# A change to a kernel

A Trainium2 kernel in raw Bass. Each change is traced through the code before it is run; then its result is given, and at the end why.

## The inputs

From the reference program:

~~~python
kernel_name = 'mk_vit_tower_cls_d1_tok_img1024_r4_cc322e'
~~~

The reference program's inputs, by name, type and shape:

~~~text
x: float32 [8, 256, 256, 1]
cls_tok: float32 [1, 1, 256]
L0_tok_Wa: float32 [1024, 1]
L0_tok_ba: float32 [1]
L0_tok_Wd1: float32 [3072, 3]
L0_tok_bd1: float32 [3]
L0_tok_Wd2: float32 [12288, 3]
L0_tok_bd2: float32 [3]
L0_tok_Wd3: float32 [49152, 3]
L0_tok_bd3: float32 [3]
L0_attn_proj: float32 [16, 16, 64]
L0_attn_w_qkv: float32 [768, 256]
L0_attn_w_out: float32 [256, 256]
L0_attn_b_out: float32 [256]
L0_attn_gamma: float32 [256]
L0_attn_beta: float32 [256]
L0_attn_w1: float32 [1024, 256]
L0_attn_b1: float32 [1024]
L0_attn_w2: float32 [256, 1024]
L0_attn_b2: float32 [256]
L0_ffn_rw1: float32 [256, 1024]
L0_ffn_rb1: float32 [1024]
L0_ffn_rw2: float32 [1024, 8]
L0_ffn_rb2: float32 [8]
L0_ffn_w1: float32 [8, 256, 1024]
L0_ffn_b1: float32 [8, 1024]
L0_ffn_w2: float32 [8, 1024, 256]
L0_ffn_b2: float32 [8, 256]
~~~

## The kernel

This version passes the check below. Parts that the changes do not touch are left out, as marked.

~~~python
from contextlib import ExitStack
import concourse.bass as bass
from concourse import mybir
F32 = mybir.dt.float32
U32 = mybir.dt.uint32
I32 = mybir.dt.int32
ACT = mybir.ActivationFunctionType
ALU = mybir.AluOpType
AX_X = mybir.AxisListType.X
P = 128
B, IMG = 8, 256
D = IMG
SEQ = IMG + 1
HEADS, HD, FEAT = 16, 16, 64
PAIRS = HEADS // 2
HID = 4 * D
E = 8
KD = D // P
KH = HID // P
T = 2
EPS_LN, EPS_ATTN = 1e-5, 1e-8
TOKENS = B * SEQ
STRIPS = P // B
ROWS = IMG // STRIPS
REGION = 18 * P
MOE_TILES = (2 * TOKENS + E * (P - 1)) // P
PAY = D + 1 + E
VA = HD + 1
PW = 2 * VA
EXPERT = KD * HID + KH * D
LOW_LOADED = 16 * 2 * (E - 2)
ALL_LOADED = 16 * 2 * E
TURNED_FIRST = 4
ROUTING_LINKS = 17
class Chain:
    def __init__(self, eng, sem):
        self.eng, self.sem, self.n, self.base = eng, sem, 0, 0
    def link(self, ins):
        self.n += 1
        ins.then_inc(self.sem, 1)
        self.eng.wait_ge(self.sem, self.base + self.n)
    def loop(self, count, links, body):
        n = self.n
        with self.eng.Fori(0, count) as it:
            self.base = it * links
            body(it)
        assert self.n - n == links, (self.n - n, links)
        self.n, self.base = n + count * links, 0
def apart(eng, passed):
    eng.sem_inc(passed, 1)
def after(eng, sem, value):
    if not isinstance(value, int) or value > 0:
        eng.wait_ge(sem, value)
def build(nc, t):
    xs_d = nc.dram_tensor("routed_rows", (E * REGION + P, PAY), F32, kind="Internal").ap()
    pads_d = nc.dram_tensor("pad_rows", (P + B, PAY), F32, kind="Internal").ap()
    sums = t["out"].rearrange("b q n -> (b q) n")
    with ExitStack() as ctx:
        def sb(name, shape, dt=F32):
            return ctx.enter_context(nc.sbuf_tensor(name, shape, dt))
        def sem(name):
            return ctx.enter_context(nc.semaphore(name))
# ... lines 63 to 68 left out
        def cut(tensor, width):
            a = cut_at[0]
            cut_at[0] += width
            assert cut_at[0] <= tensor.shape[1], (cut_at[0], tensor.shape)
            return tensor[:, a:a + width]
        def at(tensor):
            cut_at[0] = tensor
# ... lines 76 to 81 left out
        projbd = cut(dense, KD * 8 * FEAT).rearrange("p (k n) -> p k n", k=KD)
# ... lines 83 to 108 left out
        kf = [cut(arena, T * HEADS * FEAT).rearrange("p (t c n) -> p t c n", t=T, c=KD) for _ in range(2)]
# ... lines 110 to 112 left out
        qT = [cut(arena, KD * IMG).rearrange("p (k n) -> p k n", k=KD) for _ in range(2)]
        kT = [cut(arena, KD * IMG).rearrange("p (k n) -> p k n", k=KD) for _ in range(2)]
        va = [cut(arena, T * HEADS * VA).rearrange("p (t h d) -> p t h d", t=T, h=HEADS) for _ in range(2)]
        qf = [cut(arena, PAIRS * IMG).rearrange("p (m n) -> p m n", m=PAIRS) for _ in range(2)]
# ... lines 117 to 127 left out
        lin = [cut(arena, 512) for _ in range(4)]
# ... lines 129 to 145 left out
        same = cut(small, P)
        before = cut(small, P)
# ... lines 148 to 207 left out
        bank = [ctx.enter_context(nc.psum_tensor(f"bank{i}", [P, 512], F32)) for i in range(8)]
        psT, psL, psF, psKV, psAT = bank[0], bank[1:3], bank[3:5], bank[5], bank[6:8]
# ... lines 210 to 265 left out
        f_ps = sem("f_ps")
        f_neg = sem("f_neg")
        f_read = sem("f_read")
        f_exp = sem("f_exp")
        f_sum = sem("f_sum")
# ... lines 271 to 320 left out
        def vector(name):
            return t[name].rearrange("(o n) -> o n", o=1)
        def each_image(ap):
            return ap.rearrange("s (o n) -> o s n", o=1).to_broadcast([B, STRIPS, ap.shape[1]])
        smalls = [(gamma_bc, vector("L0_attn_gamma").to_broadcast([P, D])),
                  (beta_bc, vector("L0_attn_beta").to_broadcast([P, D])),
                  (beta2_bc, vector("L0_attn_b2").to_broadcast([P, D])),
                  (bout_bc, vector("L0_attn_b_out").to_broadcast([P, D])),
                  (bd[:, 0:1], vector("L0_tok_ba").to_broadcast([P, 1])),
                  (bd[:, 1:4], vector("L0_tok_bd1").to_broadcast([P, 3])),
                  (bd[:, 4:7], vector("L0_tok_bd2").to_broadcast([P, 3])),
                  (bd[:, 7:10], vector("L0_tok_bd3").to_broadcast([P, 3])),
                  (rb2_bc, vector("L0_ffn_rb2").to_broadcast([P, E])),
                  (cx[0:B, 0, :], t["cls_tok"].rearrange("o q n -> (o q) n").to_broadcast([B, D]))]
        raws = [(raw_qkv, t["L0_attn_w_qkv"].rearrange("(m p) n -> p m n", p=P)),
                (raw_o, t["L0_attn_w_out"].rearrange("(m p) n -> p m n", p=P)),
                (raw_w1, t["L0_attn_w1"].rearrange("(m p) n -> p m n", p=P)),
                (raw_w2, t["L0_attn_w2"].rearrange("(m p) n -> p m n", p=P)),
                (raw_cols[0:64, :], t["L0_ffn_b1"].rearrange("e (k p) -> (e k) p", p=P)),
                (raw_cols[64:72, :], t["L0_attn_b1"].rearrange("(k p) -> k p", p=P)),
                (raw_cols[72:80, :], t["L0_ffn_rb1"].rearrange("(k p) -> k p", p=P)),
                (raw_cols[80:82, :], t["L0_attn_gamma"].rearrange("(k p) -> k p", p=P)),
                (raw_cols[82:84, :], t["L0_attn_beta"].rearrange("(k p) -> k p", p=P))]
        def feature_rows(par, i):
            if i < 4:
                return kf[par][:, i // 2, i % 2, :]
            return qf[par][:, 2 * (i - 4):2 * (i - 4) + 2, :].rearrange("p m n -> p (m n)")
        def block_of(raw, m, k):
            return raw[:, m, k * P:(k + 1) * P]
        turned = [(wqkvT[:, k, 0:4 * P], [block_of(raw_qkv, m, k) for m in range(4)]) for k in range(KD)]
        turned += [(wqkvT[:, :, 4 * P:6 * P], [block_of(raw_qkv, m, k) for k in range(KD) for m in (4, 5)])]
        turned += [(woT[:, :, :], [block_of(raw_o, m, k) for k in range(KD) for m in range(KD)])]
        turned += [(w1T[:, k, 4 * P * q:4 * P * (q + 1)], [block_of(raw_w1, m, k) for m in range(4 * q, 4 * q + 4)])
                   for k in range(KD) for q in range(2)]
        turned += [(w2T[:, 2 * i:2 * i + 2, :], [block_of(raw_w2, m, k) for k in (2 * i, 2 * i + 1) for m in range(KD)])
                   for i in range(KH // 2)]
        def normalize(dve, link, src, dst, n, tiles, asked, answered, count):
            apart(dve, dve_passed)
            for j in range(tiles):
                ins = dve.bn_stats(stats[0:n, j, :], src(j))
            link(ins)
            apart(dve, dve_passed)
            for j in range(tiles):
                ins = dve.bn_aggr(mv[0:n, j, :], stats[0:n, j, :])
            ins.then_inc(asked, 1)
            dve.wait_ge(answered, count)
            for j in range(tiles):
                ins = dve.tensor_scalar(dst(j), src(j), mv[0:n, j, 0:1], rstd[0:n, j, :], ALU.subtract, ALU.mult)
            return ins
        def root(pool, link, n, tiles, asked, answered, count, mv=mv, rstd=rstd):
            pool.wait_ge(asked, count)
            apart(pool, pool_passed)
            link(pool.tensor_scalar(rstd[0:n, 0:tiles, :], mv[0:n, 0:tiles, 1:2], EPS_LN, None, ALU.add))
            pool.tensor_tensor(rstd[0:n, 0:tiles, :], rstd[0:n, 0:tiles, :], neg_half[0:n, 0:tiles, :], ALU.pow
                               ).then_inc(answered, 1)
        def wait_for_expert(eng, i):
            need = eng.value_load(need_i[0:1, bass.ds(i, 1)], min_val=LOW_LOADED, max_val=ALL_LOADED)
            eng.wait_ge(experts_loaded, need)
        def store_pads(eng, half_, stored):
            eng.wait_ge(used_ready, 1)
            with eng.Fori(0, E // 2) as i:
                row = eng.value_load(pad_from[0:1, bass.ds(i + half_ * (E // 2), 1)], min_val=0,
                                     max_val=E * REGION - P - B)
                eng.dma_start(xs_d[bass.ds(row, P + B), :], pads_d[:, :]).then_inc(stored, 16)
        block = ctx.enter_context(nc.Block())
        @block.sync
        def _(sp):
# ... lines 388 to 394 left out
            for lvl, loaded, w in ((3, wd3_loaded, t["L0_tok_Wd1"]), (2, wd2_loaded, t["L0_tok_Wd2"]),
                                   (1, wd1_loaded, t["L0_tok_Wd3"])):
                m = wd[lvl].shape[1] // 3
                for c in range(3):
                    src = w.rearrange("(c s n) k -> c s (n k)", c=3, s=STRIPS)[c]
                    sp.dma_start(wd[lvl][:, m * c:m * (c + 1)], each_image(src)).then_inc(loaded, 16)
            for i, (dst, src) in enumerate(raws):
                sp.dma_start(dst, src).then_inc(first_raws_loaded if i < 2 else raw_loaded, 16)
            sp.dma_start(rw1, t["L0_ffn_rw1"].rearrange("(k p) n -> p k n", p=P)).then_inc(router_loaded, 16)
            sp.dma_start(rw2, t["L0_ffn_rw2"].rearrange("(k p) n -> p k n", p=P)).then_inc(router_loaded, 16)
            sp.wait_ge(image_ready, 1)
            for b in range(B):
                for j in range(T):
                    p0 = STRIPS * b + STRIPS // T * j
                    sp.dma_start(h[:, T * b + j, :],
                                 img[p0:p0 + STRIPS // T, :].rearrange("p (r n) -> p r n", r=ROWS)
                                 ).then_inc(relaid[min(b, 3)], 16)
            sp.wait_ge(catt_ready, PAIRS)
            sp.dma_start(cx[0:B, 2, :], catt[0:1, :, :]).then_inc(catt_moved, 16)
# ... lines 414 to 416 left out
            def load_first(e):
                sp.dma_start(experts[:, e, 0:KD * HID].rearrange("p (k n) -> p k n", k=KD),
                             t["L0_ffn_w1"][e].rearrange("(k p) n -> p k n", p=P)).then_inc(experts_loaded, 16)
            def load_second(e):
                sp.dma_start(experts[:, e, KD * HID:EXPERT].rearrange("p (k n) -> p k n", k=KH),
                             t["L0_ffn_w2"][e].rearrange("(k p) n -> p k n", p=P)).then_inc(experts_loaded, 16)
# ... lines 423 to 426 left out
            def store_h1(g, par):
                sp.wait_ge(h1_ready, g + 1)
                sp.dma_start(sums[bass.ds(g * SEQ + 1, IMG), :].rearrange("(t p) n -> p t n", p=P),
                             h[:, bass.ds(T * g, T), :]).then_inc(stored[par], 16)
# ... lines 431 to 449 left out
            def load_rows(i, par, ahead):
                if ahead:
                    sp.wait_ge(xsT_ps, i - 1)
                    sp.wait_ge(slot_ready, i - 1)
                row = sp.value_load(row_i[0:1, bass.ds(i, 1)], min_val=0, max_val=E * REGION)
                sp.dma_start(xs[par], xs_d[bass.ds(row, P), :]).then_inc(loaded[par], 16)
# ... lines 456 to 466 left out
        def _(pool):
            chain = Chain(pool, pool_step)
            link = chain.link
            def triangle(out, op, base, fill, mult, pattern):
                return pool.affine_select(out=out, in_=out, compare_op=op, fill=fill, base=base,
                                          pattern=pattern, channel_multiplier=mult)
            pool.memset(ident, 0.0)
# ... lines 474 to 477 left out
            pool.memset(first_src[:, :, :], 1.0)
            pool.memset(projbd[:, :, :], 0.0).then_inc(iota_ready, 1)
            link(pool.memset(cols, 0.0))
            triangle(ident, ALU.not_equal, 0, 1.0, 1, [[-1, P]])
# ... lines 482 to 492 left out
                      allow_small_or_imprecise_dtypes=True).then_inc(consts_ready, 1)
            link(pool.memset(padrow, 0.0))
            pool.iota(padrow[:, D:D + 1], [[0, 1]], base=TOKENS, channel_multiplier=1,
                      allow_small_or_imprecise_dtypes=True).then_inc(pad_ready, 1)
            pool.wait_ge(smalls_loaded, 16 * len(smalls))
            link(pool.tensor_tensor(beta2_bc, beta2_bc, beta_bc, ALU.add))
            def residual(g, par):
                pool.wait_ge(ln_ready, g + 1)
                after(pool, x1_ready, g - 1)
                for j in range(T):
                    ins = pool.tensor_tensor(xnb[par][:, j, :], xn[par][:, j, :], bout_bc, ALU.add)
                ins.then_inc(xnb_ready, 1)
            root(pool, link, B, 1, c_var, c_root, 1)
            for g in range(3):
                root(pool, link, P, T, t_var, t_root, g + 1, t_mv[g % 2], t_rstd[g % 2])
            residual(0, 0)
            def attention_step(g, par):
                for i in range(8):
                    u = 8 * g + i
                    pool.wait_ge(f_exp, u + 1)
                    dst = feature_rows(par, i)
                    pool.tensor_tensor(dst, dst, lin[i % 4], ALU.add).then_inc(f_sum, 1)
                    if i == 4 and (not isinstance(g, int) or g + 3 < B):
                        root(pool, link, P, T, t_var, t_root, g + 4, t_mv[1 - par], t_rstd[1 - par])
                if not isinstance(g, int) or g + 1 < B:
                    residual(g + 1, 1 - par)
            attention_step(0, 0)
            def turn(it):
                attention_step(2 * it + 1, 1)
                attention_step(2 * it + 2, 0)
            chain.loop((B - 4) // 2, 2, turn)
            for g in range(B - 3, B):
                attention_step(g, g % 2)
            def affine(g, par):
                pool.wait_ge(xh_ready, g + 1)
                tiles, n, hx = (T, P, None) if not (isinstance(g, int) and g == B) else (1, B, cx)
                after(pool, xm_ready, g - 1)
                for j in range(tiles):
                    ins = pool.tensor_tensor(x1b[par][0:n, j, :], xh[par][0:n, j, :], gamma_bc[0:n, :], ALU.mult)
                for j in range(tiles):
                    hj = h[:, bass.ds(T * g + j, 1), :].rearrange("p o n -> p (o n)") if hx is None else cx[0:B, 0, :]
                    ins = pool.tensor_tensor(hj, hj, beta_bc[0:n, :], ALU.add)
                link(ins)
# ... lines 536 to 538 left out
            def scatter(g, par):
# ... lines 540 to 546 left out
                for j in range(1 if tail else T):
                    for k in range(2):
                        n = B if tail else P
                        idx = c_place[0:B, k:k + 1] if tail else place[par][:, k, j:j + 1]
                        pool.indirect_dma_start(
                            out=xs_d[:, :], out_offset=bass.IndirectOffsetOnAxis(ap=idx, axis=0),
                            in_=pay[par][0:n, j, :], in_offset=None).then_inc(done, 16)
            root(pool, link, P, T, x_var, x_root, 1)
            affine(0, 0)
            def routing_step(g, par):
                peeled = isinstance(g, int)
                if not peeled or 1 <= g <= B + 1:
                    n, tiles = (B, 1) if peeled and g - 1 == B else (P, T)
                    root(pool, link, n, tiles, m_var, m_root, 2 * g - 1)
                    root(pool, link, n, tiles, m_var, m_root, 2 * g)
                if not peeled or g + 1 <= B:
                    n, tiles = (B, 1) if peeled and g + 1 == B else (P, T)
                    root(pool, link, n, tiles, x_var, x_root, g + 2)
                    affine(g + 1, 1 - par)
                if not peeled or g >= 2:
                    scatter(g - 2, par)
            for g in range(3):
                routing_step(g, g % 2)
            def turn(it):
                routing_step(2 * it + 3, 1)
                routing_step(2 * it + 4, 0)
# ... lines 573 to 577 left out
            def add_rows(i, par, later):
                if later:
                    pool.wait_ge(rows_added, i * 16)
                pool.wait_ge(y_ready, i + 1)
                apart(pool, pool_passed)
                pool.indirect_dma_start(
                    out=sums[:, :], out_offset=bass.IndirectOffsetOnAxis(ap=slot_ids[par][:, 0:1], axis=0),
                    in_=y[par], in_offset=None, bounds_check=TOKENS - 1, oob_is_err=False, compute_op=ALU.add).then_inc(rows_added, 16)
            add_rows(0, 0, False)
            add_rows(1, 1, True)
# ... lines 588 to 591 left out
        def _(dve):
# ... lines 593 to 595 left out
            for lvl in (1, 2, 3):
# ... lines 597 to 609 left out
                hi4 = hi.rearrange("p (r two c) -> p r two c", two=2, c=side // 2)
                def band(ap):
                    return ap.rearrange("p (r c) -> p r c", c=side // 2)
                dd = det[lvl]
# ... lines 614 to 658 left out
            for l, lvl in ((0, 3), (1, 2), (2, 1)):
# ... lines 660 to 669 left out
                hi4 = lohi[:, 2 * q:4 * q].rearrange("p (r two c) -> p r two c", two=2, c=side)
                def band(ap):
                    return ap.rearrange("p (r c) -> p r c", c=side)
                gh, gv, gd = (gate[:, 1 + 3 * l + k:2 + 3 * l + k] for k in range(3))
# ... lines 674 to 691 left out
            for i in range(2):
                dve.tensor_scalar(c_kl[0:1, 512 * i:512 * i + 512], psAT[i][0:1, :], 0.0, None, ALU.max)
                dve.tensor_scalar(c_kf[0:1, 512 * i:512 * i + 512], psAT[i][0:1, :], 0.0, None, ALU.min)
            dve.tensor_scalar(c_ql, psL[1][:, 0:PAIRS], 0.0, None, ALU.max)
            dve.tensor_scalar(c_qf, psL[1][:, 0:PAIRS], 0.0, None, ALU.min).then_inc(c_done, 1)
            dve.tensor_tensor(cx[0:B, 1, :], cx[0:B, 1, :], bout_bc[0:B, :], ALU.add)
            dve.wait_ge(image_ready, 1)
# ... lines 699 to 709 left out
            def token(g, j):
                return h[:, bass.ds(T * g + j, 1), :].rearrange("p o n -> p (o n)")
            def token_stats(g, par):
                after(dve, t_var, g)
                apart(dve, dve_passed)
                for j in range(T):
                    ins = dve.bn_stats(stats[:, j, :], token(g, j))
                link(ins)
                apart(dve, dve_passed)
                for j in range(T):
                    ins = dve.bn_aggr(t_mv[par][:, j, :], stats[:, j, :])
                ins.then_inc(t_var, 1)
            def norm_tokens(g, par):
                dve.wait_ge(t_root, g + 1)
                after(dve, xT_ps, g - 1)
                after(dve, xnb_ready, g - 1)
                for j in range(T):
                    ins = dve.tensor_scalar(xn[par][:, j, :], token(g, j), t_mv[par][:, j, 0:1], t_rstd[par][:, j, :],
                                            ALU.subtract, ALU.mult)
                ins.then_inc(ln_ready, 1)
            def v_rows(g, par):
                dve.wait_ge(v_ps, g + 1)
                after(dve, kv_ps, g - 1)
                dve.tensor_copy(va[par][:, :, :, 0:HD],
                                psL[1][:, :].rearrange("p (t h d) -> p t h d", t=T, h=HEADS)).then_inc(v_sb, 1)
            def x1_rows(g, par):
                dve.wait_ge(out_ps, g + 1)
                dve.wait_ge(xnb_ready, g + 1)
                dve.tensor_tensor(x1[:, bass.ds(T * g, T), :], psL[0][:, :].rearrange("p (t n) -> p t n", t=T),
                                  xnb[par][:, :, :], ALU.add).then_inc(x1_ready, 1)
            token_stats(0, 0)
            norm_tokens(0, 0)
            dve.wait_ge(relaid[1], 16 * T)
            token_stats(1, 1)
            dve.wait_ge(ln_ready, 1)
            dve.wait_ge(relaid[2], 16 * T)
            token_stats(2, 0)
            norm_tokens(1, 1)
            dve.wait_ge(c_ps, 4)
            dve.tensor_copy(c_kv[:, :, :], psKV[:, 0:PAIRS * PW].rearrange("p (m n) -> p m n", m=PAIRS)
                            ).then_inc(c_done, 1)
            dve.wait_ge(c_done, 5)
            v_rows(0, 0)
            def attention_step(g, par):
                peeled = isinstance(g, int)
                def negatives(i):
                    dve.wait_ge(f_ps, 8 * g + i + 1)
                    dve.tensor_scalar(feature_rows(par, i), psF[i % 2][:, :], 0.0, None, ALU.min
                                      ).then_inc(f_neg, 1)
                if peeled and g == 0:
                    dve.wait_ge(relaid[3], 16 * T * (B - 3))
                negatives(0)
                negatives(1)
                if not peeled or g + 2 < B:
                    norm_tokens(g + 2, par)
                negatives(2)
                negatives(3)
                if not peeled or g + 3 < B:
                    token_stats(g + 3, 1 - par)
                for i in range(4, 8):
                    negatives(i)
                if not peeled or g >= 1:
                    x1_rows(g - 1, 1 - par)
                dve.wait_ge(kv_ps, g + 1)
                kvv = psKV[:, 0:PAIRS * PW].rearrange("p (m n) -> p m n", m=PAIRS)
                for p0, p1, c0, c1 in ((0, FEAT, 0, VA), (FEAT, P, VA, PW)):
                    ins = dve.tensor_tensor(kvbd[p0:p1, bass.ds(g, 1), :, c0:c1].rearrange("p o m n -> p (o m) n"),
                                            kvv[p0:p1, :, c0:c1], c_kv[p0:p1, :, c0:c1], ALU.add)
                ins.then_inc(kvbd_ready, 1)
                if not peeled or g + 1 < B:
                    v_rows(g + 1, 1 - par)
                for j in range(T):
                    dve.wait_ge(attn_ps, T * g + j + 1)
                    src = psAT[j][:, 0:PAIRS * PW].rearrange("p (h d) -> p h d", h=HEADS)
                    d3 = den[:, j, :].rearrange("p (h o) -> p h o", o=1)
                    link(dve.tensor_scalar(d3, src[:, :, HD:VA], EPS_ATTN, None, ALU.add))
                    link(dve.reciprocal(den[:, j, :], den[:, j, :]))
                    dve.tensor_tensor(att[par][:, j, :].rearrange("p (h d) -> p h d", h=HEADS), src[:, :, 0:HD],
                                      d3.to_broadcast([P, HEADS, HD]), ALU.mult).then_inc(att_ready, 1)
            attention_step(0, 0)
            def turn(it):
                attention_step(2 * it + 1, 1)
                attention_step(2 * it + 2, 0)
# ... lines 793 to 795 left out
            def class_rows(part):
# ... lines 797 to 799 left out
                for m, src in pairs:
                    ins = dve.tensor_scalar(c_den[0:1, m, :, :], src[:, :, :, HD], EPS_ATTN, None, ALU.add)
                link(ins)
                part_den = c_den[0:1, 4 * part:4 * part + 4, :, :]
                link(dve.reciprocal(part_den, part_den))
                for m, src in pairs:
                    dst = catt[0:1, :, 2 * HD * m:2 * HD * (m + 1)].rearrange("p b (h d) -> p b h d", h=2)
                    den4 = c_den[0:1, m, :, :].rearrange("p b (h o) -> p b h o", o=1)
                    dve.tensor_tensor(dst, src[:, :, :, 0:HD], den4.to_broadcast([1, B, 2, HD]), ALU.mult
                                      ).then_inc(catt_ready, 1)
            class_rows(0)
            x1_rows(B - 1, 1)
            dve.wait_ge(x1_ready, B)
            def norm_x1(g, par):
                tail = isinstance(g, int) and g == B
                after(dve, x1T_ps, g - 1)
                after(dve, x1b_ready, g - 1)
                src = ((lambda j: cx[0:B, 1, :]) if tail else
                       (lambda j: x1[:, bass.ds(T * g + j, 1), :].rearrange("p o n -> p (o n)")))
                n, tiles = (B, 1) if tail else (P, T)
                normalize(dve, link, src, lambda j: xh[par][0:n, j, :], n, tiles, x_var, x_root, g + 1
                          ).then_inc(xh_ready, 1)
# ... lines 822 to 865 left out
            def settle(g, par):
# ... lines 867 to 882 left out
                dst = c_place[0:n, :].rearrange("p (k o) -> p k o", o=1) if tail else place[par][:, :, :]
                dve.tensor_copy(dst, placef[0:n, :, 0:tiles, 0]).then_inc(place_ready, 1)
            def finish_rows(g, par):
                tail = isinstance(g, int) and g == B
                n, tiles = (B, 1) if tail else (P, T)
                def hrow(j):
                    return cx[0:B, 0, :] if tail else h[:, bass.ds(T * g + j, 1), :].rearrange("p o n -> p (o n)")
# ... lines 890 to 932 left out
            def turn(it):
                routing_step(2 * it + 3, 1)
                routing_step(2 * it + 4, 0)
# ... lines 936 to 966 left out
            def weights_in(i, par):
                e = dve.value_load(owner_i[0:1, bass.ds(i, 1)], min_val=0, max_val=E - 1)
                wait_for_expert(dve, i)
                after(dve, h_ps, 2 * (i - 1))
                dve.tensor_copy(w1now[par].rearrange("p k n -> p (k n)").rearrange("p (o n) -> p o n", o=1),
                                experts[:, bass.ds(e, 1), 0:KD * HID]).then_inc(w1_ready, 1)
                after(dve, hT_sb, KH * (i - 1))
                dve.tensor_copy(b1now[par].rearrange("p (o k) -> p o k", o=1),
                                eb1T[:, bass.ds(e, 1), :]).then_inc(b1_ready, 1)
            def rows_in(i, par, turns):
                e = dve.value_load(owner_i[0:1, bass.ds(i, 1)], min_val=0, max_val=E - 1)
                dve.wait_ge(loaded[par], 16 * turns)
                after(dve, rows_added, 16 * (i - 1))
                dve.tensor_copy(gate_now[par], xs[par][:, bass.ds(e + (D + 1), 1)])
                dve.tensor_copy(slot_ids[par][:, :], xs[par][:, D:D + 1]).then_inc(slot_ready, 1)
            def tile_out(i, par):
                e = dve.value_load(owner_i[0:1, bass.ds(i, 1)], min_val=0, max_val=E - 1)
                dve.wait_ge(y_ps, i + 1)
                link(dve.tensor_tensor(ybias[par].rearrange("p (o n) -> p o n", o=1),
                                       psAT[par][:, 0:D].rearrange("p (o n) -> p o n", o=1),
                                       b2bc[:, bass.ds(e, 1), :], ALU.add))
                dve.tensor_scalar(y[par], ybias[par], gate_now[par], None, ALU.mult).then_inc(y_ready, 1)
            weights_in(0, 0)
            weights_in(1, 1)
            rows_in(0, 0, 1)
            def expert_step(i, par, turns):
                if not isinstance(i, int) or i + 2 < MOE_TILES:
                    weights_in(i + 2, par)
                if not isinstance(i, int) or i + 1 < MOE_TILES:
                    rows_in(i + 1, 1 - par, turns + par)
                tile_out(i, par)
            expert_step(0, 0, 1)
            expert_step(1, 1, 1)
            def turn(it):
                expert_step(2 * it + 2, 0, it + 2)
                expert_step(2 * it + 3, 1, it + 2)
# ... lines 1003 to 1006 left out
        def _(act):
            for dst, src in smalls:
                act.dma_start(dst, src).then_inc(smalls_loaded, 16)
            act.wait_ge(pad_ready, 1)
            act.dma_start(pads_d[0:P, :], padrow).then_inc(pads_made, 16)
# ... lines 1012 to 1018 left out
            def turned_out(u):
                dst, blocks = turned[u]
                act.wait_ge(wT_ps, u + 1)
                src = psF[u % 2][:, :]
                if len(dst.shape) == 3:
                    src = src.rearrange("p (a n) -> p a n", a=dst.shape[1])
                act.copy(dst, src).then_inc(wT_sb, 1)
            for u in range(TURNED_FIRST):
                turned_out(u)
# ... lines 1028 to 1032 left out
            act.wait_ge(wT_ps, len(turned) + 1)
            act.copy(cols, psF[len(turned) % 2][:, 0:84]).then_inc(wT_sb, 1)
            act.wait_ge(c_done, 3)
            act.activation(c_kf[0:1, :], c_kf[0:1, :], ACT.Exp)
            act.activation(c_qf, c_qf, ACT.Exp).then_inc(act_step, 1)
            def tokens_T(g, par):
                act.wait_ge(xT_ps, g + 1)
                after(act, v_ps, g - 1)
                act.copy(xnT[par][:, :, :], psT[:, :].rearrange("p (k n) -> p k n", k=KD)).then_inc(xT_sb, 1)
            def q_T(g, par):
                act.wait_ge(q_ps, g + 1)
                after(act, f_ps, 8 * (g - 1))
                act.copy(qT[par][:, :, :], psL[1][:, :].rearrange("p (k n) -> p k n", k=KD)).then_inc(q_sb, 1)
            def k_T(g, par):
                act.wait_ge(k_ps, g + 1)
                act.copy(kT[par][:, :, :], psL[0][:, :].rearrange("p (k n) -> p k n", k=KD)).then_inc(k_sb, 1)
            def att_T(g, par):
                act.wait_ge(attT_ps, g + 1)
                act.copy(attT[par][:, :, :], psT[:, :].rearrange("p (k n) -> p k n", k=KD)).then_inc(attT_sb, 1)
# ... lines 1052 to 1055 left out
            def attention_step(g, par):
                peeled = isinstance(g, int)
                def bank_out(i):
                    u = 8 * g + i
                    act.wait_ge(f_neg, u + 1)
                    after(act, f_sum, u - 3)
                    act.activation(lin[i % 4], psF[i % 2][:, :], ACT.Relu).then_inc(f_read, 1)
                    act.activation(feature_rows(par, i), feature_rows(par, i), ACT.Exp).then_inc(f_exp, 1)
                bank_out(0)
                bank_out(1)
# ... lines 1066 to 1087 left out
            def x1_T(g, par):
                tail = isinstance(g, int) and g == B
                n = B if tail else IMG
                act.wait_ge(x1T_ps, g + 1)
                for k in range(KD):
                    ins = act.activation(x1T[par][:, k, 0:n], psT[:, k * IMG:k * IMG + n], ACT.Identity,
                                         bias=betaT[:, k:k + 1], scale=gammaT[:, k:k + 1])
                ins.then_inc(x1T_sb, 1)
            def xm_T(g, par):
                tail = isinstance(g, int) and g == B
                n = B if tail else IMG
                act.wait_ge(xmT_ps, g + 1)
                act.copy(xmT[par][:, :, 0:n], psT[:, :].rearrange("p (k n) -> p k n", k=KD)[:, :, 0:n]
                         ).then_inc(xmT_sb, 1)
            def hidden(g, first_use, func, bias, dst, n):
                for i in range(4):
                    act.wait_ge(m_ps, first_use + i + 1)
                    for m in range(2):
                        ins = act.activation(dst[:, 2 * i + m, 0:n], psF[i % 2][:, m * IMG:m * IMG + n], func,
                                             bias=bias[:, 2 * i + m:2 * i + m + 1])
                    ins.then_inc(m_sb, 1)
# ... lines 1109 to 1138 left out
            def rows_T(i, par):
                act.wait_ge(xsT_ps, i + 1)
                act.copy(xsT[par], psT[:, 0:D]).then_inc(xsT_sb, 1)
            def hidden_rows(i, par):
                act.wait_ge(b1_ready, i + 1)
                for c in range(2):
                    act.wait_ge(h_ps, 2 * i + c + 1)
                    for m in range(4):
                        k = 4 * c + m
                        act.activation(hT[par][:, k, :], psUP[par][c][:, P * m:P * m + P], ACT.Silu,
                                       bias=b1now[par][:, k:k + 1]).then_inc(hT_sb, 1)
# ... lines 1150 to 1152 left out
            def expert_step(i, par):
                if not isinstance(i, int) or i + 1 < MOE_TILES:
                    hidden_rows(i + 1, 1 - par)
                if not isinstance(i, int) or i + 2 < MOE_TILES:
                    rows_T(i + 2, par)
# ... lines 1158 to 1165 left out
        def _(pe):
            def mm(out, lhsT, rhs, start=True, stop=True, **kw):
                return pe.matmul(out, lhsT, rhs, start=start, stop=stop, **kw)
            pe.wait_ge(consts_ready, 1)
            def turn_block(u):
                after(pe, wT_sb, u - 1)
                for i, src in enumerate(turned[u][1]):
                    ins = pe.transpose(psF[u % 2][:, P * i:P * i + P], src, ident)
                ins.then_inc(wT_ps, 1)
            pe.wait_ge(c_norm, 1)
# ... lines 1176 to 1181 left out
            pe.wait_ge(dots_ready, 1)
            mm(psKV[:, 0:10], same, dots).then_inc(totals_ready, 1)
            pe.wait_ge(c_done, 1)
            pe.wait_ge(wT_sb, TURNED_FIRST)
            for i in range(4):
                for k in range(KD):
                    mm(psT[:, 4 + i:5 + i], wqkvT[:, k, P * i:P * i + P], c_xT[:, k:k + 1], k == 0, k == KD - 1)
            for k in range(KD):
                ins = mm(psL[0][0:1, 0:D], c_xT[:, k:k + 1], wqkvT[:, k, 2 * D:3 * D], k == 0, k == KD - 1)
            ins.then_inc(c_ps, 1)
            pe.wait_ge(raw_loaded, 16 * (len(raws) - 2))
            for u in range(TURNED_FIRST, len(turned)):
                turn_block(u)
            pe.wait_ge(wT_sb, len(turned) - 1)
            pe.transpose(psF[len(turned) % 2][:, 0:84], raw_cols[0:84, :], ident[0:84, 0:84]).then_inc(wT_ps, 1)
            pe.wait_ge(c_done, 2)
            pe.wait_ge(direct_loaded, 16 * HEADS)
            pe.wait_ge(router_loaded, 16 * 2)
            for c in range(2):
                mm(psAT[c][0:1, :], c_kT[:, c:c + 1], projbd[:, c, :])
            for m in range(PAIRS):
                ins = mm(psL[1][:, m:m + 1], projbd[:, m // 4, P * (m % 4):P * (m % 4) + P], c_qT[:, m // 4:m // 4 + 1])
            ins.then_inc(c_ps, 1)
            def tokens_T(g, par):
                pe.wait_ge(ln_ready, g + 1)
                after(pe, xT_sb, g)
                after(pe, attT_sb, g - 2)
                for j in range(T):
                    for k in range(KD):
                        ins = pe.transpose(psT[:, k * IMG + j * P:k * IMG + j * P + P],
                                           xn[par][:, j, k * P:k * P + P], ident)
                ins.then_inc(xT_ps, 1)
            def qk(g, par, half_):
                if half_:
                    dst, done = psL[0], k_ps
                else:
                    dst, done = psL[1], q_ps
                    pe.wait_ge(xT_sb, g + 1)
                    after(pe, v_sb, g)
                for m in range(KD):
                    c0 = D * half_ + P * m
                    for k in range(KD):
                        ins = mm(dst[:, m * IMG:(m + 1) * IMG], wqkvT[:, k, c0:c0 + P], xnT[par][:, k, :],
                                 k == 0, k == KD - 1)
                ins.then_inc(done, 1)
            def values(g, par):
                pe.wait_ge(q_sb, g + 1)
                for j in range(T):
                    for k in range(KD):
                        ins = mm(psL[1][:, j * D:(j + 1) * D], xnT[par][:, k, j * P:j * P + P],
                                 wqkvT[:, k, 2 * D:3 * D], k == 0, k == KD - 1)
                ins.then_inc(v_ps, 1)
            def features(g, par, i):
                u = 8 * g + i
                after(pe, f_read, u - 1)
                if i < 4:
                    ins = mm(psF[i % 2][:, :], kT[par][:, i % 2, (i // 2) * P:(i // 2) * P + P], projbd[:, i % 2, :])
                else:
                    for m in range(2):
                        pair = 2 * (i - 4) + m
                        c0 = P * (pair % 4)
                        ins = mm(psF[i % 2][:, m * IMG:(m + 1) * IMG], projbd[:, pair // 4, c0:c0 + P],
                                 qT[par][:, pair // 4, :])
                ins.then_inc(f_ps, 1)
            def att_T(g, par):
                pe.wait_ge(att_ready, T * g + T)
                pe.wait_ge(xT_sb, g + 3 if not isinstance(g, int) or g + 3 <= B else B)
                for j in range(T):
                    for k in range(KD):
                        ins = pe.transpose(psT[:, k * IMG + j * P:k * IMG + j * P + P],
                                           att[par][:, j, k * P:k * P + P], ident)
                ins.then_inc(attT_ps, 1)
            def out_rows(g, par):
                pe.wait_ge(attT_sb, g + 1)
                pe.wait_ge(k_sb, g + 3 if not isinstance(g, int) or g + 3 <= B else B)
                for j in range(T):
                    for k in range(KD):
                        ins = mm(psL[0][:, j * D:(j + 1) * D], attT[par][:, k, j * P:j * P + P], woT[:, k, :],
                                 k == 0, k == KD - 1)
                ins.then_inc(out_ps, 1)
            def key_values(g, par):
                pe.wait_ge(f_sum, 8 * g + 4)
                pe.wait_ge(v_sb, g + 1)
                for m in range(PAIRS):
                    c0 = P * (m % 4)
                    for j in range(T):
                        ins = mm(psKV[:, m * PW:(m + 1) * PW], kf[par][:, j, m // 4, c0:c0 + P],
                                 va[par][:, j, 2 * m:2 * m + 2, :].rearrange("p h d -> p (h d)"), j == 0, j == T - 1)
                ins.then_inc(kv_ps, 1)
            def attend(g, par):
                pe.wait_ge(f_sum, 8 * g + 8)
                pe.wait_ge(kvbd_ready, g + 1)
                after(pe, att_ready, T * g)
                for j in range(T):
                    for m in range(PAIRS):
                        ins = mm(psAT[j][:, m * PW:(m + 1) * PW], qf[par][:, m, j * P:j * P + P],
                                 kvbd[:, bass.ds(g, 1), m, :].rearrange("p o n -> p (o n)"))
                    ins.then_inc(attn_ps, 1)
            def class_attend(part):
                for i in range(4):
                    m = 4 * part + i
                    mm(psCA[part][i][0:1, 0:B * PW].rearrange("p (b n) -> p b n", b=B), c_qf[:, m:m + 1],
                       kvbd[:, :, m, :]).then_inc(c_attn_ps, 1)
            tokens_T(0, 0)
            pe.wait_ge(c_done, 4)
            for m in range(PAIRS):
                ins = mm(psKV[:, m * PW:(m + 1) * PW], c_kf[0:1, m * P:m * P + P],
                         c_va[0:1, 2 * m:2 * m + 2, :].rearrange("p h d -> p (h d)"))
            ins.then_inc(c_ps, 1)
            pe.wait_ge(wT_sb, len(turned) + 1)
            qk(0, 0, 0)
            qk(0, 0, 1)
            tokens_T(1, 1)
            values(0, 0)
            pe.wait_ge(c_done, 5)
            def attention_step(g, par):
                peeled = isinstance(g, int)
                pe.wait_ge(k_sb, g + 1)
                features(g, par, 0)
                features(g, par, 1)
                if not peeled or g + 1 < B:
                    qk(g + 1, 1 - par, 0)
                features(g, par, 2)
                features(g, par, 3)
                if not peeled or g >= 1:
                    att_T(g - 1, 1 - par)
                if not peeled or g + 1 < B:
                    qk(g + 1, 1 - par, 1)
                features(g, par, 4)
                features(g, par, 5)
                if not peeled or g + 2 < B:
                    tokens_T(g + 2, par)
                if not peeled or g >= 1:
                    out_rows(g - 1, 1 - par)
                features(g, par, 6)
                features(g, par, 7)
                key_values(g, par)
                if not peeled or g + 1 < B:
                    values(g + 1, 1 - par)
                attend(g, par)
            attention_step(0, 0)
            with pe.Fori(0, (B - 4) // 2) as it:
                attention_step(2 * it + 1, 1)
                attention_step(2 * it + 2, 0)
            for g in range(B - 3, B):
                attention_step(g, g % 2)
            pe.wait_ge(v_sb, B)
            class_attend(0)
            att_T(B - 1, 1)
            out_rows(B - 1, 1)
            pe.wait_ge(catt_ready, 4)
            class_attend(1)
            def class_out():
                pe.wait_ge(catt_moved, 16)
                pe.wait_ge(x1T_sb, 2)
                for k in range(KD):
                    ins = pe.transpose(psT[:, k * B:(k + 1) * B], cx[0:B, 2, k * P:k * P + P], ident[0:B, 0:B])
                ins.then_inc(cattT_ps, 1)
                pe.wait_ge(cattT_sb, 1)
                for k in range(KD):
                    ins = mm(psL[1][0:B, 0:D], c_attT[:, k, :], woT[:, k, :], k == 0, k == KD - 1)
                ins.then_inc(c_out_ps, 1)
            def x1_T(g, par):
                tail = isinstance(g, int) and g == B
                n, tiles = (B, 1) if tail else (P, T)
                pe.wait_ge(xh_ready, g + 1)
                after(pe, xmT_sb, g - 1)
                after(pe, x1T_sb, g)
                for j in range(tiles):
                    for k in range(KD):
                        ins = pe.transpose(psT[:, k * IMG + j * P:k * IMG + j * P + n],
                                           xh[par][0:n, j, k * P:k * P + P], ident[0:n, 0:n])
                ins.then_inc(x1T_ps, 1)
            def xm_T(g, par):
                tail = isinstance(g, int) and g == B
                n, tiles = (B, 1) if tail else (P, T)
                pe.wait_ge(xm_ready, g + 1)
                after(pe, x1T_sb, g + 2 if not isinstance(g, int) or g + 2 <= B else B + 1)
                for j in range(tiles):
                    for k in range(KD):
                        ins = pe.transpose(psT[:, k * IMG + j * P:k * IMG + j * P + n],
                                           pay[par][0:n, j, k * P:k * P + P], ident[0:n, 0:n])
                ins.then_inc(xmT_ps, 1)
            def hidden(first_use, w, src, n):
                for i in range(4):
                    after(pe, m_sb, first_use + i - 1)
                    for m in range(2):
                        c0 = P * (2 * i + m)
                        for k in range(KD):
                            ins = mm(psF[i % 2][:, m * IMG:m * IMG + n], w[:, k, c0:c0 + P], src[:, k, 0:n],
                                     k == 0, k == KD - 1)
                    ins.then_inc(m_ps, 1)
            def mlp_out(g, par, j, first_use):
                tail = isinstance(g, int) and g == B
                n = B if tail else P
                if j == 0:
                    pe.wait_ge(m_sb, first_use + 4)
                    after(pe, h1_ready, g)
                for k in range(KH):
                    ins = mm(psO[j][0:n, 0:D], gT[:, k, j * P:j * P + n], w2T[:, k, :], k == 0, k == KH - 1)
                ins.then_inc(mlp_ps, 1)
            def router_out(g, par, first_use):
                tail = isinstance(g, int) and g == B
                n, tiles = (B, 1) if tail else (P, T)
                pe.wait_ge(m_sb, first_use + 4)
                for j in range(tiles):
                    for k in range(KH):
                        ins = mm(psLG[0:n, j * E:(j + 1) * E], rT[:, k, j * P:j * P + n], rw2[:, k, :],
                                 k == 0, k == KH - 1)
                ins.then_inc(lg_ps, 1)
            def ranks(g):
                pe.wait_ge(mask_ready, g + 1)
                mm(psRK[:, 0:E], before, mask[:, 0, :])
                mm(psRK[:, E:2 * E], before, mask[:, 1, :], True, False)
                mm(psRK[:, E:2 * E], ones, mask[:, 0, :], False, True)
                mm(psRK[:, 2 * E:3 * E], ones, mask[:, 0, :], True, False)
                mm(psRK[:, 2 * E:3 * E], ones, mask[:, 1, :], False, True).then_inc(rk_ps, 1)
            x1_T(0, 0)
            def routing_step(g, par):
                peeled = isinstance(g, int)
                mlp_use = 8 * g - 4 if not peeled or g else 0
                def router_use(g):
                    return 8 * g if not isinstance(g, int) or g <= B else 8 * g - 4
# ... lines 1405 to 1430 left out
            pe.wait_ge(tables_ready, 1)
            def weights(e, c0, n):
                return experts[:, bass.ds(e, 1), c0:c0 + n].rearrange("p o n -> p (o n)")
            def rows_T(i, par, turns):
                pe.wait_ge(loaded[par], 16 * turns)
                after(pe, xsT_sb, i)
                for k in range(KD):
                    ins = pe.transpose(psT[:, k * P:(k + 1) * P], xs[par][:, k * P:k * P + P], ident)
                ins.then_inc(xsT_ps, 1)
            def up(i, par):
                pe.wait_ge(w1_ready, i + 1)
                pe.wait_ge(xsT_sb, i + 1)
                after(pe, hT_sb, KH * (i - 1))
                for c in range(2):
                    for m in range(4):
                        c0 = P * (4 * c + m)
                        for k in range(KD):
                            ins = mm(psUP[par][c][:, P * m:P * m + P], w1now[par][:, k, c0:c0 + P],
                                     xsT[par][:, k * P:k * P + P], k == 0, k == KD - 1)
                    ins.then_inc(h_ps, 1)
            def down(i, par):
                e = pe.value_load(owner_i[0:1, bass.ds(i, 1)], min_val=0, max_val=E - 1)
                wait_for_expert(pe, i)
                pe.wait_ge(hT_sb, KH * (i + 1))
                after(pe, y_ready, i - 1)
                for k in range(KH):
                    ins = mm(psAT[par][:, 0:D], hT[par][:, k, :], weights(e, KD * HID + k * D, D), k == 0, k == KH - 1)
                ins.then_inc(y_ps, 1)
# ... lines 1459 to 1461 left out
            def expert_step(i, par, turns):
                if not isinstance(i, int) or i + 1 < MOE_TILES:
                    up(i + 1, 1 - par)
                if not isinstance(i, int) or i + 2 < MOE_TILES:
                    rows_T(i + 2, par, turns + 1)
                down(i, par)
# ... lines 1468 to 1474 left out
_INS = ["x", "cls_tok", "L0_tok_Wa", "L0_tok_ba", "L0_tok_Wd1", "L0_tok_bd1", "L0_tok_Wd2", "L0_tok_bd2",
# ... lines 1476 to 1478 left out
def kernel(**inputs):
# ... lines 1480 to 1485 left out
    for name in _INS:
        a = _np.ascontiguousarray(inputs[name])
        arrays[f"in_{name}"] = a
        tensors[name] = nc.dram_tensor(f"in_{name}", a.shape, _mybir.dt.from_np(a.dtype), kind="ExternalInput").ap()
    tensors["out"] = nc.dram_tensor("out_tokens", (B, SEQ, D), F32, kind="ExternalOutput").ap()
# ... lines 1491 to 1494 left out
~~~

## The check

Each version is built for the chip and then run in the instruction-level simulator with its race detector on. The run must end, and the outputs must be finite and agree with the reference within bounds. A version can fail by a data race, a semaphore race, a deadlock, NaN or inf, wrong values, a read of memory that it has not written, or a refusal by the build. The simulator fills memory that was never written with NaN and refuses most reads of bytes that still belong to an earlier tile. The race detector takes semaphore waits and drains, with what follows from them, as order. Queue order serves between TensorE's matmuls and transposes, except in the row-tile case below; on another engine it does not order a compute instruction's write after an earlier compute instruction's read, whatever the distance. It also counts as data races, when nothing orders them, two engines on one PSUM bank and 32-partition quadrant, reads included; two matmuls from different row tiles of one tiling mode into one bank and quadrant; and two Pool instructions in which different Q7 cores both read or both write the same 16 partitions, the cores being counted from each operand's start partition. A wait on an engine's compute instruction covers its earlier compute instructions. Most reads of SBUF or PSUM bytes last written under another tensor's name are refused, padding included.

## Change 1, to the kernel above

~~~diff
--- before.py
+++ after.py
@@ -1240,8 +1240,9 @@
                     for m in range(2):
                         pair = 2 * (i - 4) + m
                         c0 = P * (pair % 4)
-                        ins = mm(psF[i % 2][:, m * IMG:(m + 1) * IMG], projbd[:, pair // 4, c0:c0 + P],
-                                 qT[par][:, pair // 4, :])
+                        r0 = 32 * (pair % 4)
+                        ins = mm(psF[i % 2][:, m * IMG:(m + 1) * IMG], projbd[r0:r0 + 32, pair // 4, c0:c0 + P],
+                                 qT[par][r0:r0 + 32, pair // 4, :])
                 ins.then_inc(f_ps, 1)
             def att_T(g, par):
                 pe.wait_ge(att_ready, T * g + T)
~~~

### Trace

**Step 1. The hunk.**
There is one hunk, in `features(g, par, i)` on the PE queue, in the branch `i >= 4`. It adds `r0 = 32 * (pair % 4)`. The stationary operand becomes `projbd[r0:r0 + 32, pair // 4, c0:c0 + P]` and the moving operand `qT[par][r0:r0 + 32, pair // 4, :]`. The output `psF[i % 2][:, m * IMG:(m + 1) * IMG]` and the increment of `f_ps` stay as they were. The banks concerned are psF, that is bank[3] and bank[4]. No semaphore, allocation or output shape changes.

**Step 2. Indices by hand.**
`pair = 2 * (i - 4) + m`, KD = 2, PAIRS = 8.
- i = 4: pairs 0, 1; k = 0; r0 = 0, 32; c0 = 0, 128; bank psF[0].
- i = 5: pairs 2, 3; k = 0; r0 = 64, 96; c0 = 256, 384; bank psF[1].
- i = 6: pairs 4, 5; k = 1; r0 = 0, 32; c0 = 0, 128; bank psF[0].
- i = 7: pairs 6, 7; k = 1; r0 = 64, 96; c0 = 256, 384; bank psF[1].

The row slice ends at 128 at most and the column slice at 512, so every access is inside its tensor.

**Step 3. Do the values survive a contraction of 32 rows?**
One k tile holds 128 / HD = 8 heads of 16 rows. A pair is two heads, so 32 rows, and gives 2 * FEAT = 128 columns. `projbd` has 8 * FEAT = 512 columns per k and starts from `pool.memset(projbd[:, :, :], 0.0)`. The name and `direct_loaded` at 16 * HEADS point to 16 diagonal blocks, whose loads are left out. With such blocks at rows 16h and columns 64h, columns c0 to c0 + 127 are non-zero only in rows r0 to r0 + 31. The dropped rows then contribute exact zeros, so the arithmetic is unchanged.

**Step 4. Are the operands legal?**
Both operands start at the same partition, one of 0, 32, 64, 96, with 32 rows. The output starts at partition 0 and has 128 partitions and 256 columns. The Trainium skill's page on TensorE allows operands to start at those four partitions, and the row tile follows from them. The printed `mm` passes no position of its own, so nothing contradicts the start partitions. No printed line gives the builder a reason to refuse.

**Step 5. Are the reads ordered after their writers?**
ACT writes `qT[par]` in `q_T`, ending in `.then_inc(q_sb, 1)`. The PE queue waits `pe.wait_ge(q_sb, g + 1)` in `values(g, par)`, which comes before `features(g, par, 4)`. The read is a subset of the former one. The reuse of qT is held by `after(act, f_ps, 8 * (g - 1))`.

**Step 6. Do the two matmuls of one unit meet in a bank?**
For g = 0, i = 4, the stream on PE is:
- m = 0: row tile 0 (rows 0 to 31) writes psF[0], partitions 0 to 127, columns 0 to 255.
- m = 1: row tile 32 (rows 32 to 63) writes psF[0], partitions 0 to 127, columns 256 to 511.

Between them stands no instruction and no wait. `after(pe, f_read, u - 1)` is issued once, ahead of both, and `ins.then_inc(f_ps, 1)` follows only the second. Both use 32 rows by 128 columns, hence one tiling mode. Both outputs cover all four quadrants of one 2 KiB bank. Disjoint columns do not help: the Trainium skill's PSUM page makes the bank and quadrant the unit, and says two TensorE writes from different row tiles into one raise a collision and that software must synchronise them. The check grants queue order on TensorE except across row tiles. The old version used all 128 rows for both, a single row tile, so queue order served. Here it does not.

**Step 7. The other trips.**
i = 5 puts row tiles 64 and 96 both into psF[1], and i = 6 and 7 repeat the pattern. A middle trip, g = 3, and the last, g = 7, run the same code. Across units, i = 6 after i = 4 in psF[0] is held: `f_read` at u - 1 means unit u - 2 was read, and that read followed `f_neg` and `f_ps`. Only the pair inside a unit lies open.

**Step 8. Forecast.**
The values agree, given block-diagonal loads, and the slices look legal. The fault met first is at g = 0, i = 4: two row tiles writing one bank and quadrants back to back with no wait between them. It is present on every schedule, since it lies in straight-line issue. A data race in PSUM is expected; a refusal by the build over the 32-row operands is a smaller possibility.

Verdict before the run: it fails with a data race (chance of passing: 5 in 100).

### Result

The version failed with a data race.

~~~text
PsumBankConflict: PSUM bank conflict (core 0): PE WRITE(bank3) and the earlier PE WRITE(bank3) both use PSUM bank 3, partitions 0-31, and nothing orders them: the earlier instruction is PE instruction #113 and engine PE is only synchronized with PE instructions through #107. PSUM collision: two Tensor Engine matmuls from different row tiles (stationary operands at SBUF partitions 0 and 32, tiling mode 32x128) write the same PSUM bank quadrant (partitions 0-127 and 0-127) without ordering. The PE array runs different row tiles of one tiling mode concurrently; on trn2 this is NRT error 1004 (PSUM_COLLISION) at 4 or more fp32 columns per matmul and silently wrong sums at 1-2 columns.
Prior Instruction I-3794 :  PE Matmult wait:S[f_read]>=3 out=[dt.float32@bank3_set:[[512, 128], [1, 256]]] in=[dt.float32@arena_set+7168:[[32768, 32], [1, 256]], dt.float32@dense_set+8192:[[9280, 32], [1, 128]]] start_tensor_calc=True stop_tensor_calc=True tile_size=(32, 128) tile_position=(0, 0) 
Current Instruction I-3795 :  PE Matmult out=[dt.float32@bank3_set+256:[[512, 128], [1, 256]]] in=[dt.float32@arena_set+1055744:[[32768, 32], [1, 256]], dt.float32@dense_set+305280:[[9280, 32], [1, 128]]] start_tensor_calc=True stop_tensor_calc=True tile_size=(32, 128) tile_position=(32, 0)  update:S[f_ps]++1
~~~

## Trying a fix

Step 6 found this: PE WRITE(bank3) #113 is pair 0 at tile_position (0, 0), and I-3795 is pair 1 at (32, 0) in the same bank. A repair needs one row tile per unit; pairs i - 4 and i share r0, so regrouping needs no new wait.

~~~diff
--- before.py
+++ after.py
@@ -1239,5 +1239,5 @@
                 else:
                     for m in range(2):
-                        pair = 2 * (i - 4) + m
+                        pair = (i - 4) + 4 * m
                         c0 = P * (pair % 4)
                         r0 = 32 * (pair % 4)
@@ -1276,5 +1276,5 @@
                 for j in range(T):
                     for m in range(PAIRS):
-                        ins = mm(psAT[j][:, m * PW:(m + 1) * PW], qf[par][:, m, j * P:j * P + P],
+                        ins = mm(psAT[j][:, m * PW:(m + 1) * PW], qf[par][:, 2 * (m % 4) + m // 4, j * P:j * P + P],
                                  kvbd[:, bass.ds(g, 1), m, :].rearrange("p o n -> p (o n)"))
                     ins.then_inc(attn_ps, 1)
~~~

Units 4 to 7 now use row tiles 0, 32, 64 and 96, one each, so queue order covers both writes of a unit; f_read separates units in a bank. Slot 2 * (i - 4) + m holds pair (i - 4) + 4 * m, and attend reads slot 2 * (m % 4) + m // 4, its inverse. The risks are a left-out reader of qf, loads that are not block-diagonal, and f_ps increments from different row tiles. A pass is likely. Chance of passing: 88 in 100.

The patched version passed the check.

The pass confirms that the 32-row slices agree with the reference and that the permuted `qf` slots match what `attend` reads; no left-out reader of `qf` spoiled it. The patched version was not run on a chip. The patch cures the fault and keeps the narrow contraction, giving up only the pair order in `qf` and row-tile overlap inside a unit. "A repair needs one row tile per unit" is too strong: a completion wait between the matmuls could also order them.

## Why change 1 failed

The rule is in the message and on the Trainium skill's PSUM page: two TensorE writes from different row tiles of one tiling mode into one bank and quadrant have to be synchronised, and disjoint columns do not help. Before the change both matmuls used all 128 rows, a single row tile, so queue order served.

The fault is real on a chip too: the skill page measures error 1004 at 4 or more fp32 columns, and here there are 256.

The trace in hindsight. Step 6 decided the case and holds. Step 7 extends it to i = 5, 6 and 7; no run shows those pairs colliding.

Step 3 inferred the block-diagonal layout of `projbd` from left-out loads. The patched version keeps the 32-row slices and agrees with the reference, which supports that inference. The refusal by the build that steps 4 and 8 kept open is settled: the failing version was built with these operands.

To carry over. When a change narrows matmul operands to part of the 128 rows, list for each PSUM bank and quadrant the row tiles that write it. Two different ones of one tiling mode with no wait between them can collide on trn2, even at disjoint columns. Regrouping the work so that the writes to a bank with no wait between them share a row tile can restore the order without a new wait; here `f_read` already separates the writes of different units.
